# A change to a kernel

A Trainium2 kernel in raw Bass. Each change is traced through the code before it is run; then its result is given, and at the end why.

## The inputs

The reference program's inputs, by name, type and shape:

~~~text
x: float32 [32, 64, 256]
ctx_1024: float32 [32, 64, 128]
fside_BxSx2_0: float32 [32, 64, 2]
L0_xattn_Wq: float32 [256, 256]
L0_xattn_Wkv: float32 [128, 512]
L0_xattn_Wout: float32 [256, 256]
L0_xattn_bout: float32 [256]
L0_ffn_gamma: float32 [256]
L0_ffn_beta: float32 [256]
L0_ffn_mu: float32 [256, 16, 128]
L0_ffn_scale: float32 [1]
L0_ffn_W1: float32 [16, 256, 64]
L0_ffn_b1: float32 [16, 64]
L0_ffn_W2: float32 [16, 64, 256]
L0_ffn_b2: float32 [16, 256]
~~~

## The kernel

This version passes the check below. Parts that the changes do not touch are left out, as marked.

~~~python
import concourse.bass as bass
from concourse import mybir
from contextlib import ExitStack
F32 = mybir.dt.float32
F32R = mybir.dt.float32r
ALU = mybir.AluOpType
ACT = mybir.ActivationFunctionType
AX = mybir.AxisListType
P = 128
BATCH, SEQ, DIM, CDIM = 32, 64, 256, 128
TILES = BATCH * SEQ // P
KD = DIM // P
HEADS, HD = 32, 8
EXPERTS, SLOTS, HID = 16, 128, 64
ES = EXPERTS * SLOTS
AHEAD = 4
BANK = 512
LN_EPS = 1e-5
L2_EPS = 1e-12
ROPE_FREQ = (1.0, 0.01)
SAFE = 80.0
GROUPS = 4
HC = HID + 1
VC = HD + 1
VBUF = 3
NQ = 4
LATE = 5
def wait(eng, sem, value):
    if isinstance(value, int) and value <= 0:
        return
    eng.wait_ge(sem, value)
def build(nc, x, ctx_in, pos, Wq, Wkv, Wout, bout, gamma, beta, mu, scale, W1, b1, W2, b2, out):
    ctx = ExitStack()
    with ctx:
        def sb(name, *shape, dt=F32):
            return ctx.enter_context(nc.sbuf_tensor(name, list(shape), dt))
        def split(name, *shape):
            return sb(name + "_h", *shape, dt=F32R), sb(name + "_l", *shape, dt=F32R)
        def sem(name):
            return ctx.enter_context(nc.semaphore(name))
        ident = sb("ident", P, P)
        ones = sb("ones", P, P)
        wqkv = split("wqkv", P, KD + 2, DIM)
# ... lines 44 to 61 left out
        hmask = sb("hmask", P, 4)
        hmask_g = sb("hmask_g", P, 16)
        xa = sb("xa", P, TILES, DIM)
        ctile = sb("ctile", P, TILES, CDIM)
        st1 = sb("st1", P, TILES, 6)
        ln1 = sb("ln1", P, 8, TILES)
        xl = sb("xl", P, 2, DIM)
        xn = sb("xn", P, 2, DIM)
        xT = split("xT", P, 3, P)
        ra = sb("ra", P, 64, 8)
        rb = sb("rb", P, 64, 8)
        qkr = sb("qkr", P, 2, DIM)
        qT = sb("qT", P, 2, P)
        kT = sb("kT", P, 2, 4, P)
# ... lines 76 to 94 left out
        bank = [ctx.enter_context(nc.psum_tensor(f"bank{i}", [P, BANK], F32)) for i in range(8)]
# ... lines 96 to 100 left out
        mu_loaded = sem("mu_loaded")
        w12_loaded = sem("w12_loaded")
        wb_loaded = sem("wb_loaded")
        ctx_loaded = [sem("ctx_loaded0"), sem("ctx_loaded1")]
        bout_loaded = sem("bout_loaded")
        ident_step = sem("ident_step")
        consts_pool = sem("consts_pool")
# ... lines 108 to 114 left out
        muss_clamped = sem("muss_clamped")
# ... lines 116 to 118 left out
        rb_ready = sem("rb_ready")
# ... lines 120 to 134 left out
        xT_filled = sem("xT_filled")
        xT_split = sem("xT_split")
        xT_ready = sem("xT_ready")
        qk_filled = sem("qk_filled")
        v_filled = sem("v_filled")
        ropeab_done = sem("ropeab_done")
        qk_roped = sem("qk_roped")
        v_ready = sem("v_ready")
        q_filled = sem("q_filled")
        k_filled = sem("k_filled")
        q_ready = sem("q_ready")
        k0_ready = sem("k0_ready")
        k1_ready = sem("k1_ready")
# ... lines 148 to 153 left out
        pT_ready = sem("pT_ready")
# ... lines 155 to 158 left out
        oT_ready = sem("oT_ready")
        a_filled = sem("a_filled")
        x1_ready = sem("x1_ready")
# ... lines 162 to 200 left out
        ctx_d = ctx_in.rearrange("b s d -> (b s) d").rearrange("(t p) d -> p t d", p=P)
        pos_d = pos.rearrange("b s c -> (b s) c").rearrange("(t p) c -> p t c", p=P)
        out_d = out.rearrange("b s d -> (b s) d").rearrange("(t p) d -> p t d", p=P)
        def row(v, n):
            return v.rearrange("(a d) -> a d", a=1).broadcast_to([P, n])
        PER = BANK // (2 * HC)
        HG = [range(i, min(i + PER, EXPERTS)) for i in range(0, EXPERTS, PER)]
        GG = [(HG[i][0], HG[min(i + 1, len(HG) - 1)][-1] + 1) for i in range(0, len(HG), 2)]
        LB = (0, 1, 2, 5)
        HB = (4, 5, 3)
        def flat(t):
            return t[:].rearrange("p a b -> p (a b)")
        wqkv_raw = flat(pT)[:, 0:(KD + 2) * DIM].rearrange("p (k n) -> p k n", n=DIM)
        w1_raw, w2_raw = w12_raw[:, 0, :], w12_raw[:, 1, :]
        musq = [flat(eb), w12_raw[:, 0, :]]
        mu_rb = flat(eb)
# ... lines 217 to 221 left out
        XW = EXPERTS * 2 * HC
# ... lines 223 to 226 left out
        block = ctx.enter_context(nc.Block())
        @block.sync
        def _(sp):
            def load_ctx(i):
                n = TILES // 2
                sp.dma_start(ctile[:, n * i:n * i + n, :], ctx_d[:, n * i:n * i + n, :]).then_inc(ctx_loaded[i], 16)
            def store(t, p):
                sp.wait_ge(yo_ready, t + 1)
                sp.dma_start(out_d[:, t, :], yo[:, p, :]).then_inc(stored[p], 16)
            sp.dma_start(xa[:, 0:AHEAD, :], x_d[:, 0:AHEAD, :]).then_inc(x_loaded[0], 16)
            load_ctx(0)
            sp.dma_start(wqkv_raw[:, 0:KD, :], Wq.rearrange("(k p) n -> p k n", p=P)).then_inc(wqkv_loaded, 16)
            sp.dma_start(wqkv_raw[:, KD:KD + 2, :], Wkv.rearrange("p (k n) -> p k n", k=2)).then_inc(wqkv_loaded, 16)
            sp.dma_start(posb[:], pos_d).then_inc(pos_loaded, 16)
            sp.dma_start(xa[:, AHEAD:TILES, :], x_d[:, AHEAD:TILES, :]).then_inc(x_loaded[1], 16)
            sp.dma_start(scaleb[:], row(scale, 1)).then_inc(small_loaded, 16)
            sp.dma_start(boutb[:], row(bout, DIM)).then_inc(bout_loaded, 16)
            load_ctx(1)
            for k in range(KD):
                sp.dma_start(w1_raw[:, k * 1024:(k + 1) * 1024].rearrange("p (e h) -> p e h", h=HID),
                             W1[:, k * P:(k + 1) * P, :].rearrange("e p h -> p e h")).then_inc(w12_loaded, 16)
            sp.dma_start(w2_raw.rearrange("p (k d) -> p k d", d=DIM),
                         W2.rearrange("e h d -> (e h) d").rearrange("(k p) d -> p k d", p=P)).then_inc(w12_loaded, 16)
            sp.dma_start(wo[:], Wout.rearrange("(k p) n -> p k n", p=P)).then_inc(wo_loaded, 16)
            sp.dma_start(mu_raw[:], mu.rearrange("(k p) e s -> p k (e s)", p=P)).then_inc(mu_loaded, 16)
            sp.wait_ge(mu_ready, NQ * KD)
            sp.dma_start(b1b.rearrange("p e h -> p (e h)"), row(b1.rearrange("e h -> (e h)"), EXPERTS * HID))\
                .then_inc(wb_loaded, 16)
            sp.dma_start(b2s[:], b2).then_inc(wb_loaded, 16)
            sp.dma_start(gammab, row(gamma, DIM)).then_inc(wb_loaded, 16)
            sp.dma_start(betab, row(beta, DIM)).then_inc(wb_loaded, 16)
            with sp.Fori(0, TILES // 2) as i:
                for p in range(2):
                    store(i * 2 + p, p)
            for p in range(2):
                sp.wait_ge(stored[p], 16 * TILES // 2)
        @block.gpsimd
        def _(pool):
            g = nc.gpsimd
            g.memset(ident[:], 0.0).then_inc(ident_step, 1)
            pool.wait_ge(ident_step, 1)
            g.affine_select(out=ident[:], in_=ident[:], compare_op=ALU.not_equal, fill=1.0, base=0,
# ... lines 269 to 273 left out
            def rsqrt(a, r, tmp, step, base):
                n = r.shape[1]
                g.tensor_tensor(tmp[0], a, mhalf[:, 0:n], ALU.pow).then_inc(step, 1)
                g.tensor_tensor(tmp[2], a, mhalf[:, 0:n], ALU.mult).then_inc(step, 1)
                pool.wait_ge(step, base + 1)
                g.tensor_tensor(tmp[1], tmp[0], tmp[0], ALU.mult).then_inc(step, 1)
                pool.wait_ge(step, base + 3)
                g.tensor_tensor(tmp[1], tmp[1], tmp[2], ALU.mult).then_inc(step, 1)
                pool.wait_ge(step, base + 4)
                g.tensor_tensor(tmp[1], tmp[1], threehalf[:, 0:n], ALU.add).then_inc(step, 1)
                pool.wait_ge(step, base + 5)
                return g.tensor_tensor(r, tmp[0], tmp[1], ALU.mult)
            def norm_x(t):
                wait(pool, xT_filled, t - 1)
                g.tensor_scalar(xn[:, t % 2, :], xa[:, t, :], ln1[:, 4, t].unsqueeze(1), ln1[:, 6, t].unsqueeze(1),
                                ALU.subtract, ALU.mult).then_inc(xn_ready, 1)
                if t == 0:
                    pool.wait_ge(bout_loaded, 16)
                g.tensor_tensor(xa[:, t, :], xa[:, t, :], boutb[:], ALU.add).then_inc(xb_ready, 1)
            def rope_sums(t):
                pool.wait_ge(ropeab_done, t * 2 + 2)
                wait(pool, q_filled, t)
                for e in range(2):
                    g.tensor_tensor(qkr[:].rearrange("p a (n e) -> p (a n) e", e=2)[:, :, e],
                                    ra[:].rearrange("p h (c e) -> p (h c) e", e=2)[:, :, e],
                                    rb[:].rearrange("p h (c e) -> p (h c) e", e=2)[:, :, 1 - e],
                                    ALU.add).then_inc(qk_roped, 1)
            def deviations(L, t0, t1, step, base, done):
                rsqrt(L[:, 5, t0:t1], L[:, 6, t0:t1], (L[:, 1, t0:t1], L[:, 3, t0:t1], L[:, 7, t0:t1]), step, base)\
                    .then_inc(done, 1)
            def split_pool(raw, halves, base, done):
                high, low = halves
                g.tensor_copy(high, raw).then_inc(split_step, 1)
                pool.wait_ge(split_step, base + 1)
                g.tensor_tensor(low, raw, high.bitcast(F32), ALU.subtract).then_inc(done, 1)
            def split_w(j):
                raw, halves, c = (w1_raw, w1, j) if j < NQ else (w2_raw, w2, j - NQ)
                if j == 0:
                    pool.wait_ge(w12_loaded, 48)
                cols = slice(c * BANK, (c + 1) * BANK)
                split_pool(raw[:, cols], [flat(h)[:, cols] for h in halves], j, w12_ready)
            def square_mu(c):
                if c == 0:
                    pool.wait_ge(mu_loaded, 16)
                cols = slice(c * BANK, (c + 1) * BANK)
                for k in range(KD):
                    g.tensor_tensor(musq[k][:, cols], mu_raw[:, k, cols], mu_raw[:, k, cols], ALU.mult)\
                        .then_inc(musq_ready, 1)
                pool.wait_ge(musq_ready, c * 3 + 2)
                g.tensor_tensor(musq[0][:, cols], musq[0][:, cols], musq[1][:, cols], ALU.add).then_inc(musq_ready, 1)
            def mu_norms():
                pool.wait_ge(muss_clamped, NQ)
                R = [mu_r[:, i, :] for i in range(5)]
                rsqrt(R[0], R[1], (R[2], R[3], R[4]), mur_step, 0).then_inc(mur_ready, 1)
            def clear_xw():
                g.memset(w12f[:, 0:XW], 0.0).then_inc(xw_step, 1)
                pool.wait_ge(xw_step, 1)
                for b in range(2):
                    g.memset(xw[64 * b:64 * b + 64, :, b * HC + HID:b * HC + HC], 1.0).then_inc(xw_const, 1)
                pool.wait_ge(xw_const, 2)
            def scale_mu(c, k):
                if k == 0:
                    pool.wait_ge(rb_ready, c + 1)
                cols, n = slice(c * BANK, (c + 1) * BANK), c * KD + k
                g.tensor_tensor(mu_raw[:, k, cols], mu_raw[:, k, cols], mu_rb[:, cols], ALU.mult)\
                    .then_inc(muscale_step, 1)
                pool.wait_ge(muscale_step, n + 1)
                split_pool(mu_raw[:, k, cols], [h[:, k, cols] for h in mun], 2 * NQ + n, mu_ready)
            def step(s, *work):
                if s + 1 < TILES:
                    rope_sums(s + 1)
                if s + 3 < TILES:
                    norm_x(s + 3)
                for what, at in work:
                    what(*at)
# ... lines 349 to 373 left out
            def affine(t, p):
                pool.wait_ge(z_ready, t + 1)
                g.tensor_tensor(xl[:, p, :], xl[:, p, :], gammab, ALU.mult).then_inc(aff_step, 1)
                pool.wait_ge(aff_step, t + 1)
                g.tensor_tensor(xl[:, p, :], xl[:, p, :], betab, ALU.add).then_inc(xl_ready, 1)
            def row_scale(t, p):
                s = sm2[:, p, :]
                pool.wait_ge(ss_clamped, t + 1)
                rsqrt(s[:, 0:1], s[:, 3:4], (s[:, 1:2], s[:, 2:3], s[:, 4:5]), rn_step, t * 6).then_inc(rn_step, 1)
                pool.wait_ge(rn_step, t * 6 + 6)
                wait(pool, e_ready, (t - 1) * 4)
                g.tensor_tensor(rn[:, p:p + 1], s[:, 3:4], scaleb[:], ALU.mult).then_inc(rn_ready, 1)
# ... lines 386 to 402 left out
        def _(act):
            a = nc.scalar
            act.wait_ge(wqkv_loaded, 32)
            a.copy(flat(wqkv[0]), flat(wqkv_raw)).then_inc(wqkv_step, 1)
            act.wait_ge(ang_ready, 1)
            a.activation(ang[:], ang[:], ACT.Sin).then_inc(sin_ready, 1)
            def exp_group(t, gr):
                act.wait_ge(sub_done, t * 4 + gr + 1)
                g = pb[:, t % 2, gr].rearrange("p h k -> p (h k)")
                a.activation(g, g, ACT.Exp, scale=HD ** -0.5).then_inc(p_ready, 1)
            def pT_copy(t, gr):
                act.wait_ge(pT_filled, t * 4 + gr + 1)
                if gr == 0:
                    wait(act, o_filled, t)
                a.copy(pT[:, 4 * gr:4 * gr + 4, :].rearrange("p a b -> p (a b)"), bank[6 + gr % 2][:])\
                    .then_inc(pT_ready, 1)
            def v_copy(t):
                act.wait_ge(v_filled, t + 1)
                wait(act, o_filled, t - VBUF + 1)
                for b in range(2):
                    for j in range(2):
                        src = bank[6][64 * b:64 * b + 64, 0:DIM].rearrange(
                            "p (n j d) -> p n j d", j=2, d=HD)[:, :, j, :]
                        a.copy(vw[64 * j:64 * j + 64, t % VBUF, b, :, j * VC:j * VC + HD], src).then_inc(v_ready, 1)
            def q_copy(t):
                act.wait_ge(q_filled, t + 1)
                wait(act, s_filled, t * 4)
                a.copy(qT[:], bank[6][:, DIM:2 * DIM].rearrange("p (j n) -> p j n", j=2)).then_inc(q_ready, 1)
            def k1_copy(t):
                for j in range(4):
                    a.activation(kT[:, 1, j, :], bank[7][:, 3 * P:4 * P], ACT.Copy, scale=hmask[:, j:j + 1])\
                        .then_inc(k1_ready, 1)
            def oT_copy(t, b=5):
                act.wait_ge(onT_filled, t + 1)
                a.copy(oT[:], bank[b][:, 0:DIM]).then_inc(oT_ready, 1)
            def xT_high(t):
                act.wait_ge(xT_filled, t + 1)
                a.copy(flat(xT[0]), bank[7][:, 0:3 * P]).then_inc(xT_split, 1)
            def rb_copy(c):
                act.wait_ge(rb_filled, c + 1)
                a.copy(mu_rb[:, c * BANK:(c + 1) * BANK], bank[7][:]).then_inc(rb_ready, 1)
            def step(s, norms=None):
                if s >= 1:
                    pT_copy(s - 1, 3)
                if s + 1 < TILES:
                    v_copy(s + 1)
                else:
                    act.wait_ge(w12_ready, 2 * NQ)
                    sumsq(0, 0)
                exp_group(s, 0)
                if s + 2 < TILES:
                    xT_high(s + 2)
                exp_group(s, 1)
                if norms is not None:
                    rb_copy(norms)
                if s + 1 < TILES:
                    q_copy(s + 1)
                    k1_copy(s + 1)
                pT_copy(s, 0)
                exp_group(s, 2)
                pT_copy(s, 1)
                if s >= 1:
                    oT_copy(s - 1)
                exp_group(s, 3)
                pT_copy(s, 2)
            def sumsq(t, p):
                act.wait_ge(xl_ready, t + 1)
                a.activation(sq, xl[:, p, :], ACT.Square, accum_out=ss[:, p:p + 1]).then_inc(ss_ready, 1)
            def slot_exps(t, p, chunks=range(4)):
                if 0 in chunks:
                    act.wait_ge(rn_ready, t + 1)
                    wait(act, es_ready, t)
                for c in chunks:
                    act.wait_ge(l_filled, t * 4 + c + 1)
                    a.activation(eb[:, 4 * c:4 * c + 4, :].rearrange("p a b -> p (a b)"), bank[LB[c]][:], ACT.Exp,
                                 scale=rn[:, p:p + 1], bias=nshift[:]).then_inc(e_ready, 1)
            def eT_copy(t, groups):
                for gr in groups:
                    act.wait_ge(eT_filled, t * 4 + gr + 1)
                    a.copy(eT[:, 4 * gr:4 * gr + 4, :].rearrange("p a b -> p (a b)"),
                           bank[(6, 7, 0, 1)[gr]][:]).then_inc(eT_act, 1)
            def gelus(t):
                for i, (e0, e1) in enumerate(GG):
                    act.wait_ge(hn_ready, t * len(HG) + min(2 * i + 2, len(HG)))
                    a.activation(hb[:, e0:e1], hb[:, e0:e1], ACT.Gelu).then_inc(h_ready, 1)
            def gT_high(t):
                for c in range(2):
                    act.wait_ge(g_filled, t * 2 + c + 1)
                    a.copy(gT[0][:, 4 * c:4 * c + 4, :].rearrange("p a b -> p (a b)"), bank[(6, 3)[c]][:])\
                        .then_inc(gT_split, 1)
            def ffn_step(s, p, last=False, sums=True):
                eT_copy(s, range(4) if last else (0, 2))
                gelus(s)
                if not last:
                    slot_exps(s + 1, 1 - p)
                gT_high(s)
                if sums:
                    sumsq(s + 2, p)
# ... lines 501 to 521 left out
        def _(dve):
# ... lines 523 to 528 left out
            def moments(st, L, t0, t1, var_scale, var_bias, step, base, done):
                L = [L[:, i, t0:t1] for i in range(8)]
# ... lines 531 to 537 left out
                dve.wait_ge(step, base + 5)
                v.tensor_scalar(L[3], L[3], DIM / 4.0, None, ALU.mult).then_inc(step, 1)
                dve.wait_ge(step, base + 6)
                v.tensor_tensor(L[2], L[2], L[3], ALU.add).then_inc(step, 1)
# ... lines 542 to 548 left out
            PI = 3.141592653589793
            PI32 = 3.1415925
            TURN_HI, ROUND = 6.28125, 12582912.0
            TURN_LO = 2 * PI - TURN_HI
            dve.wait_ge(pos_loaded, 16)
            for f in range(2):
                v.tensor_scalar(ang[:, 1, :, :, f], posb[:], ROPE_FREQ[f], None, ALU.mult).then_inc(ang_step, 1)
            dve.wait_ge(ang_step, 2)
            v.tensor_scalar(ang[:, 0], ang[:, 1], PI / 2, None, ALU.add).then_inc(ang_step, 1)
            dve.wait_ge(ang_step, 3)
            v.tensor_scalar(turns[:], ang[:], 1 / (2 * PI), ROUND, ALU.mult, ALU.add).then_inc(ang_step, 1)
            dve.wait_ge(ang_step, 4)
            v.tensor_scalar(turns[:], turns[:], ROUND, None, ALU.subtract).then_inc(ang_step, 1)
            dve.wait_ge(ang_step, 5)
            af, tf = (z[:].rearrange("p a t c f -> p (a t c f)") for z in (ang, turns))
# ... lines 564 to 568 left out
            dve.wait_ge(ang_step, 7)
            v.tensor_scalar(af, af, PI32, -PI32, ALU.min, ALU.max).then_inc(ang_ready, 1)
            def xT_low(t):
                dve.wait_ge(xT_split, t + 1)
                v.tensor_tensor(flat(xT[1]), bank[7][:, 0:3 * P], flat(xT[0]).bitcast(F32), ALU.subtract)\
                    .then_inc(xT_ready, 1)
            def rope_products(t):
                dve.wait_ge(qk_filled, t + 1)
                src = bank[4][:].rearrange("p (h c) -> p h c", c=8)
                v.tensor_tensor(ra[:], src, cosb[:, t, :].unsqueeze(1).broadcast_to([P, 64, 8]), ALU.mult)\
                    .then_inc(ropeab_done, 1)
                v.tensor_tensor(rb[:], src, sinb[:, t, :].unsqueeze(1).broadcast_to([P, 64, 8]), ALU.mult)\
                    .then_inc(ropeab_done, 1)
            def k_copy(t):
                dve.wait_ge(k_filled, t + 1)
                wait(dve, oT_ready, t - 1)
                v.tensor_tensor(kT[:, 0], bank[5][:, DIM:DIM + P].unsqueeze(1).broadcast_to([P, 4, P]),
                                hmask[:].unsqueeze(2).broadcast_to([P, 4, P]), ALU.mult).then_inc(k0_ready, 1)
            def softmax_max(t, gr):
                dve.wait_ge(s_filled, t * 4 + gr + 1)
                v.reduce_max(mx[:, gr, :], bank[gr][:].rearrange("p (h k) -> p h k", k=SEQ), AX.X)\
                    .then_inc(max_done, 1)
            def softmax_sub(t, gr):
                dve.wait_ge(max_done, t * 4 + gr + 1)
                v.tensor_tensor(pb[:, t % 2, gr], bank[gr][:].rearrange("p (h k) -> p h k", k=SEQ),
                                mx[:, gr, :].unsqueeze(2).broadcast_to([P, 8, SEQ]), ALU.subtract)\
                    .then_inc(sub_done, 1)
            def normalise(t):
                dve.wait_ge(o_filled, t + 1)
                o = bank[4][:, 0:HEADS * VC].rearrange("p (h c) -> p h c", c=VC)
                v.reciprocal(rc[:], o[:, :, HD]).then_inc(rc_done, 1)
                dve.wait_ge(rc_done, t + 1)
                v.tensor_tensor(on[:].rearrange("p (h d) -> p h d", d=HD), o[:, :, 0:HD],
                                rc[:].unsqueeze(2).broadcast_to([P, HEADS, HD]), ALU.mult).then_inc(on_ready, 1)
            def residual(t, b=5):
                dve.wait_ge(a_filled, t + 1)
                dve.wait_ge(xb_ready, t + 1)
                v.tensor_tensor(xa[:, t, :], bank[b][:, 0:DIM], xa[:, t, :], ALU.add).then_inc(x1_ready, 1)
            def stats(t):
                dve.wait_ge(x1_ready, t + 1)
                v.bn_stats(st2[:, t, :], xa[:, t, :]).then_inc(st2_ready, 1)
            def mu_clamp(q):
                dve.wait_ge(muss_ready, q + 1)
                v.tensor_scalar(mu_r[:, 0, 4 * q:4 * q + 4], bank[7][:, 3 * P:3 * P + 4], L2_EPS * L2_EPS, None, ALU.max)\
                    .then_inc(muss_clamped, 1)
            def step(s, norms=None):
                if s + 1 < TILES:
                    rope_products(s + 1)
                softmax_max(s, 0)
                softmax_sub(s, 0)
                if s + 1 == TILES:
                    xlT_copy(0, 6)
                    clamp(0, 0)
                if s >= 2:
                    residual(s - 2)
                softmax_max(s, 1)
                softmax_sub(s, 1)
                if s + 2 < TILES:
                    xT_low(s + 2)
                if norms is not None:
                    mu_clamp(norms)
                softmax_max(s, 2)
                softmax_sub(s, 2)
                if s >= 1:
                    normalise(s - 1)
                softmax_max(s, 3)
                softmax_sub(s, 3)
                if s + 1 < TILES:
                    k_copy(s + 1)
                if s >= 2:
                    stats(s - 2)
            def center(t, p):
                wait(dve, xlT_filled, t - 1)
                v.tensor_scalar(xl[:, p, :], xa[:, t, :], ln2[:, 4, t].unsqueeze(1), ln2[:, 6, t].unsqueeze(1),
                                ALU.subtract, ALU.mult).then_inc(z_ready, 1)
            def clamp(t, p):
                dve.wait_ge(ss_ready, t + 1)
                wait(dve, rn_ready, t - 1)
                v.tensor_scalar(sm2[:, p, 0:1], ss[:, p:p + 1], L2_EPS * L2_EPS, None, ALU.max)\
                    .then_inc(ss_clamped, 1)
            def xlT_copy(t, b=2):
                dve.wait_ge(xlT_filled, t + 1)
                v.tensor_copy(flat(xlT[0]), bank[b][:, 0:DIM]).then_inc(xlT_split, 1)
                dve.wait_ge(xlT_split, t + 1)
                v.tensor_tensor(flat(xlT[1]), bank[b][:, 0:DIM], flat(xlT[0]).bitcast(F32), ALU.subtract)\
                    .then_inc(xlT_ready, 1)
# ... lines 655 to 659 left out
            for e in range(2):
# ... lines 661 to 664 left out
                v.tensor_scalar(dst.rearrange("p t c f -> p (t c) f"), ang[:, 1].rearrange("p t c f -> p (t c) f"),
                                1.0 - 2.0 * e, None, ALU.mult).then_inc(rope_ready, 1)
            dve.wait_ge(x_loaded[1], 16)
            for t in range(AHEAD, AHEAD + 6):
# ... lines 669 to 701 left out
            def xw_copy(t):
                for c in range(2):
                    dve.wait_ge(xw_filled, t * 2 + c + 1)
                    for b in range(2):
                        rows = slice(64 * b, 64 * b + 64)
                        v.tensor_tensor(xw[rows, 8 * c:8 * c + 8, b * HC:b * HC + HID],
                                        bank[2 + c][rows].rearrange("p (e h) -> p e h", h=HID),
                                        b1b[rows, 8 * c:8 * c + 8, :], ALU.add).then_inc(xw_ready, 1)
            def eT_copy(t, gr):
                dve.wait_ge(eT_filled, t * 4 + gr + 1)
                v.tensor_copy(eT[:, 4 * gr:4 * gr + 4, :].rearrange("p a b -> p (a b)"), bank[(6, 7, 0, 1)[gr]][:])\
                    .then_inc(eT_dve, 1)
            def sums(t, p):
                wait(dve, esT_filled, t)
                dve.wait_ge(e_ready, t * 4 + 4)
                v.reduce_sum(es[:], eb[:], AX.X).then_inc(es_ready, 1)
                dve.wait_ge(es_ready, t + 1)
                v.reduce_sum(rs[:, p, 0:1], es[:], AX.X).then_inc(rs_step, 1)
                dve.wait_ge(rs_step, t * 2 + 1)
                v.reciprocal(rs[:, p, 1:2], rs[:, p, 0:1]).then_inc(rs_step, 1)
            def hidden(t, last):
                for i, gr in enumerate(HG):
                    if i == 3 and not last:
                        eT_copy(t, 3)
                    n, e0 = len(gr), gr[0]
                    dve.wait_ge(h_filled, t * len(HG) + i + 1)
                    src = bank[HB[i % 3]][:, 0:n * 2 * HC].rearrange("p (n b c) -> p n b c", b=2, c=HC)
                    v.reciprocal(rh[:, e0:e0 + n, :], src[:, :, :, HID]).then_inc(rh_done, 1)
                    dve.wait_ge(rh_done, t * len(HG) + i + 1)
                    v.tensor_tensor(hb[:, e0:e0 + n], src[:, :, :, 0:HID],
                                    rh[:, e0:e0 + n, :].unsqueeze(3).broadcast_to([P, n, 2, HID]),
                                    ALU.mult).then_inc(hn_ready, 1)
            def gT_low(t):
                dve.wait_ge(esT_filled, t + 1)
                v.tensor_copy(esT[:], bank[7][0:EXPERTS, 0:P]).then_inc(esT_ready, 1)
                for c in range(2):
                    high, low = (h[:, 4 * c:4 * c + 4, :].rearrange("p a b -> p (a b)") for h in gT)
                    dve.wait_ge(gT_split, t * 2 + c + 1)
                    v.tensor_tensor(low, bank[(6, 3)[c]][:], high.bitcast(F32), ALU.subtract).then_inc(gT_ready, 1)
            def finish(t, p):
                dve.wait_ge(y_filled, t + 1)
                dve.wait_ge(rs_step, t * 2 + 2)
                if not isinstance(t, int) or t >= 2:
                    dve.wait_ge(stored[p], (t - p) * 8)
                v.scalar_tensor_tensor(out=yo[:, p, :], in0=bank[4][:, 0:DIM], scalar=rs[:, p, 1:2], in1=xa[:, t, :],
                                       op0=ALU.mult, op1=ALU.add).then_inc(yo_ready, 1)
# ... lines 748 to 781 left out
        def _(pe):
            mm = nc.tensor.matmul
            pe.wait_ge(consts_pool, 4)
            def mm3(o, a, b, first=True, last=True):
                mm(o, a[1], b[0], start=first, stop=False)
                mm(o, a[0], b[1], start=False, stop=False)
                return mm(o, a[0], b[0], start=False, stop=last)
            def transpose_x(t):
                pe.wait_ge(xn_ready, t + 1)
                pe.wait_ge(ctx_loaded[t // 8], 16)
                if t == 1:
                    pe.wait_ge(xT_ready, 1)
                wait(pe, pT_ready, (t - 2) * 4)
                for k in range(KD):
                    nc.tensor.transpose(bank[7][:, k * P:(k + 1) * P], xn[:, t % 2, k * P:(k + 1) * P], ident[:])
                nc.tensor.transpose(bank[7][:, 2 * P:3 * P], ctile[:, t, :], ident[:]).then_inc(xT_filled, 1)
            def project_qk(t):
                pe.wait_ge(xT_ready, t + 1)
                if t <= 2:
                    wait(pe, ropeab_done, t * 2)
                wait(pe, on_ready, t - 2)
                for k in range(KD):
                    mm3(bank[4][:, 0:DIM], [h[:, k, :] for h in xT], [h[:, k, :] for h in wqkv],
                        first=(k == 0), last=(k == KD - 1))
                mm3(bank[4][:, DIM:2 * DIM], [h[:, KD, :] for h in xT], [h[:, KD, :] for h in wqkv])\
                    .then_inc(qk_filled, 1)
            def project_v(t):
                wait(pe, pT_ready, (t - 1) * 4 - 1)
                if t == 1:
                    pe.wait_ge(v_ready, 4)
                mm3(bank[6][:, 0:DIM], [h[:, KD, :] for h in xT], [h[:, KD + 1, :] for h in wqkv])\
                    .then_inc(v_filled, 1)
            def transpose_kq(t):
                pe.wait_ge(qk_roped, t * 2 + 2)
                wait(pe, x1_ready, t - 2)
                if t == 1:
                    pe.wait_ge(k0_ready, 1)
                nc.tensor.transpose(bank[5][:, DIM:DIM + P], qkr[:, 1, 0:P], ident[:]).then_inc(k_filled, 1)
                pe.wait_ge(v_ready, t * 4 + 4)
                for j in range(2):
                    nc.tensor.transpose(bank[6][:, (2 + j) * P:(3 + j) * P], qkr[:, 0, j * P:(j + 1) * P], ident[:])
                pe.wait_ge(xT_ready, min(t + 2, TILES))
                if 4 <= t < 4 + NQ:
                    pe.wait_ge(muss_clamped, t - 3)
                if 9 <= t < 9 + NQ:
                    pe.wait_ge(rb_ready, t - 8)
                nc.tensor.transpose(bank[7][:, 3 * P:4 * P], qkr[:, 1, P:2 * P], ident[:]).then_inc(q_filled, 1)
            def logits(t):
                pe.wait_ge(q_ready, t + 1)
                pe.wait_ge(k0_ready, t + 1)
                pe.wait_ge(k1_ready, t * 4 + 4)
                wait(pe, sub_done, t * 4)
                for half in range(2):
                    for b in range(2):
                        for g in range(GROUPS):
                            rows, cols = slice(32 * g, 32 * g + 32), slice(64 * b, 64 * b + 64)
                            m = mm(bank[g][cols, 256 * half:256 * half + 256].rearrange("p (j n) -> p j n", j=4),
                                   qT[rows, half, cols], kT[rows, half, :, cols], start=True, stop=True)
                            if half and b:
                                m.then_inc(s_filled, 1)
            def transpose_p(t, gr):
                pe.wait_ge(p_ready, t * 4 + gr + 1)
                if gr == 0:
                    pe.wait_ge(q_ready, min(t + 2, TILES))
                    if t + 1 == TILES:
                        pe.wait_ge(xlT_ready, 1)
                if gr == 1:
                    pe.wait_ge(xT_ready, min(t + 3, TILES))
                    pe.wait_ge(k1_ready, min(t + 2, TILES) * 4)
                if gr >= 2:
                    pe.wait_ge(pT_ready, t * 4 + gr - 1)
                for i in range(4):
                    m = nc.tensor.transpose(bank[6 + gr % 2][:, i * P:(i + 1) * P],
                                            pb[:, t % 2, gr, 2 * i:2 * i + 2, :].rearrange("p h k -> p (h k)"),
                                            ident[:])
                m.then_inc(pT_filled, 1)
            def attend(t, g0):
                pe.wait_ge(pT_ready, t * 4 + g0 + 2)
                if g0 == 0:
                    pe.wait_ge(v_ready, t * 4 + 4)
                    pe.wait_ge(ropeab_done, min(t + 3, TILES) * 2)
                    wait(pe, on_ready, t)
                for g in (g0, g0 + 1):
                    for half in range(2):
                        for r in range(2):
                            n = (half * GROUPS + g) * 2 + r
                            for b in range(2):
                                m = mm(bank[4][64 * b:64 * b + 64, n * 2 * VC:(n + 1) * 2 * VC],
                                       pT[:, 4 * g + 2 * half + r, 64 * b:64 * b + 64], vw[:, t % VBUF, b, n, :],
                                       start=True, stop=True)
                if g0:
                    m.then_inc(o_filled, 1)
            def transpose_o(t, b=5):
                pe.wait_ge(on_ready, t + 1)
                if t + 1 == TILES:
                    pe.wait_ge(xlT_ready, 1)
                for k in range(KD):
                    m = nc.tensor.transpose(bank[b][:, k * P:(k + 1) * P], on[:, k * P:(k + 1) * P], ident[:])
                m.then_inc(onT_filled, 1)
            def project_out(t, b=5):
                pe.wait_ge(oT_ready, t + 1)
                for k in range(KD):
                    m = mm(bank[b][:, 0:DIM], oT[:, k * P:(k + 1) * P], wo[:, k, :], start=(k == 0), stop=(k == KD - 1))
                m.then_inc(a_filled, 1)
            def mu_sums(q):
                pe.wait_ge(musq_ready, q * 3 + 3)
                for e in range(4):
                    c = 4 * q + e
                    m = mm(bank[7][:, 3 * P + e:3 * P + e + 1], musq[0][:, c * SLOTS:(c + 1) * SLOTS], ones[:, 0:1],
                           start=True, stop=True)
                m.then_inc(muss_ready, 1)
            def spread_norms(c):
                pe.wait_ge(mur_ready, 1)
                pe.wait_ge(xT_ready, 8 + c + 3)
                for e in range(4):
                    m = mm(bank[7][:, e * SLOTS:(e + 1) * SLOTS],
                           mu_r[:, 1, 4 * c + e].unsqueeze(1).broadcast_to([P, P]), ident[:], start=True, stop=True)
                m.then_inc(rb_filled, 1)
            def step(s):
                logits(s)
                if s >= 1:
                    transpose_p(s - 1, 3)
                if s + 1 < TILES:
                    project_v(s + 1)
                else:
                    pe.wait_ge(pT_ready, s * 4 - 1)
                    transpose_xl(0, 0, 6)
                if s >= 2:
                    if s == 2:
                        pe.wait_ge(wo_loaded, 16)
                    project_out(s - 2)
                if s >= 1:
                    pe.wait_ge(pT_ready, s * 4)
                if 3 <= s < 3 + NQ:
                    mu_sums(s - 3)
                if s + 2 < TILES:
                    transpose_x(s + 2)
                if s >= 1:
                    attend(s - 1, 0)
                if 8 <= s < 8 + NQ:
                    spread_norms(s - 8)
                if s + 1 < TILES:
                    transpose_kq(s + 1)
                if s >= 1:
                    attend(s - 1, 2)
                if s + 1 == TILES:
                    pe.wait_ge(mu_ready, NQ * KD)
                transpose_p(s, 0)
                if s + 1 == TILES:
                    pe.wait_ge(sub_done, s * 4 + 1)
                    slot_logits(0, (0,))
                transpose_p(s, 1)
                if s >= 1:
                    transpose_o(s - 1)
                if s + 2 < TILES:
                    project_qk(s + 2)
                if s + 1 == TILES:
                    pe.wait_ge(sub_done, s * 4 + 2)
                    slot_logits(0, (1,))
                transpose_p(s, 2)
            def transpose_xl(t, p, b=2):
                pe.wait_ge(xl_ready, t + 1)
                wait(pe, xw_ready, t * 4 - 2)
                for k in range(KD):
                    m = nc.tensor.transpose(bank[b][:, k * P:(k + 1) * P], xl[:, p, k * P:(k + 1) * P], ident[:])
                m.then_inc(xlT_filled, 1)
            def slot_logits(t, chunks=range(4)):
                pe.wait_ge(xlT_ready, t + 1)
                for c in chunks:
                    if c < 2:
                        wait(pe, (eT_act, eT_dve)[c], (t * 2, t * 2 - 1)[c])
                    elif c == 3:
                        wait(pe, hn_ready, (t - 1) * len(HG) + 5)
                    for k in range(KD):
                        m = mm3(bank[LB[c]][:], [h[:, k, :] for h in xlT],
                                [h[:, k, c * BANK:(c + 1) * BANK] for h in mun], first=(k == 0), last=(k == KD - 1))
                    m.then_inc(l_filled, 1)
            def expand(t):
                pe.wait_ge(e_ready, t * 4 + 3)
                for c in range(2):
                    for k in range(KD):
                        m = mm3(bank[2 + c][:], [h[:, k, :] for h in xlT],
                                [h[:, k, c * BANK:(c + 1) * BANK] for h in w1], first=(k == 0), last=(k == KD - 1))
                    m.then_inc(xw_filled, 1)
            def transpose_e(t):
                for gr in range(4):
                    pe.wait_ge(e_ready, t * 4 + gr + 1)
                    for i in range(4):
                        m = nc.tensor.transpose(bank[(6, 7, 0, 1)[gr]][:, i * P:(i + 1) * P], eb[:, 4 * gr + i, :],
                                                ident[:])
                    m.then_inc(eT_filled, 1)
            def dispatch(t):
                pe.wait_ge(xw_ready, t * 4 + 4)
                for i, gr in enumerate(HG):
                    if i == 0:
                        wait(pe, yo_ready, t)
                    if i >= 3:
                        pe.wait_ge(hn_ready, t * len(HG) + i - 2)
                    for n, e in enumerate(gr):
                        m = mm(bank[HB[i % 3]][:, n * 2 * HC:(n + 1) * 2 * HC], eb[:, e, :], xw[:, e, :],
                               start=True, stop=True)
                    m.then_inc(h_filled, 1)
# ... lines 984 to 997 left out
            def contract(t):
                pe.wait_ge(esT_ready, t + 1)
                mm(bank[4][:, 0:DIM], esT[:], b2s[:], start=True, stop=False)
                for i in range(EXPERTS // 2):
                    pe.wait_ge(gT_ready, t * 2 + i // 4 + 1)
                    m = mm3(bank[4][:, 0:DIM], [h[:, i, :] for h in gT], [h[:, i, :] for h in w2],
                            first=False, last=(i == EXPERTS // 2 - 1))
                m.then_inc(y_filled, 1)
# ... lines 1006 to 1048 left out
_INS = ['x', 'ctx_1024', 'fside_BxSx2_0', 'L0_xattn_Wq', 'L0_xattn_Wkv', 'L0_xattn_Wout', 'L0_xattn_bout',
        'L0_ffn_gamma', 'L0_ffn_beta', 'L0_ffn_mu', 'L0_ffn_scale', 'L0_ffn_W1', 'L0_ffn_b1', 'L0_ffn_W2',
        'L0_ffn_b2']
def kernel(**inputs):
# ... lines 1053 to 1058 left out
    for name in _INS:
        a = _np.ascontiguousarray(inputs[name])
        arrays[f"in_{name}"] = a
        args.append(nc.dram_tensor(f"in_{name}", a.shape, _mybir.dt.from_np(a.dtype), kind="ExternalInput").ap())
    out = nc.dram_tensor("out", (BATCH, SEQ, DIM), F32, kind="ExternalOutput").ap()
# ... lines 1064 to 1067 left out
~~~

## The check

Each version is built for the chip and then run in the instruction-level simulator with its race detector on. The run must end, and the outputs must be finite and agree with the reference within bounds. A version can fail by a data race, a semaphore race, a deadlock, NaN or inf, wrong values, a read of memory that it has not written, or a refusal by the build. The simulator fills memory that was never written with NaN and refuses most reads of bytes that still belong to an earlier tile.

## Change 1, to the kernel above

~~~diff
--- before.py
+++ after.py
@@ -430,7 +430,7 @@
                 a.copy(qT[:], bank[6][:, DIM:2 * DIM].rearrange("p (j n) -> p j n", j=2)).then_inc(q_ready, 1)
             def k1_copy(t):
                 for j in range(4):
-                    a.activation(kT[:, 1, j, :], bank[7][:, 3 * P:4 * P], ACT.Copy, scale=hmask[:, j:j + 1])\
+                    a.activation(kT[:, 1, j, :], bank[5][:, 3 * P:4 * P], ACT.Copy, scale=hmask[:, j:j + 1])\
                         .then_inc(k1_ready, 1)
             def oT_copy(t, b=5):
                 act.wait_ge(onT_filled, t + 1)
@@ -440,29 +440,29 @@
                 a.copy(flat(xT[0]), bank[7][:, 0:3 * P]).then_inc(xT_split, 1)
             def rb_copy(c):
                 act.wait_ge(rb_filled, c + 1)
-                a.copy(mu_rb[:, c * BANK:(c + 1) * BANK], bank[7][:]).then_inc(rb_ready, 1)
+                a.copy(mu_rb[:, c * BANK:(c + 1) * BANK], bank[6][:]).then_inc(rb_ready, 1)
             def step(s, norms=None):
                 if s >= 1:
                     pT_copy(s - 1, 3)
+                if norms is not None:
+                    rb_copy(norms)
+                exp_group(s, 0)
+                if s + 2 < TILES:
+                    xT_high(s + 2)
                 if s + 1 < TILES:
                     v_copy(s + 1)
                 else:
                     act.wait_ge(w12_ready, 2 * NQ)
                     sumsq(0, 0)
-                exp_group(s, 0)
-                if s + 2 < TILES:
-                    xT_high(s + 2)
                 exp_group(s, 1)
-                if norms is not None:
-                    rb_copy(norms)
                 if s + 1 < TILES:
                     q_copy(s + 1)
                     k1_copy(s + 1)
                 pT_copy(s, 0)
                 exp_group(s, 2)
-                pT_copy(s, 1)
                 if s >= 1:
                     oT_copy(s - 1)
+                pT_copy(s, 1)
                 exp_group(s, 3)
                 pT_copy(s, 2)
             def sumsq(t, p):
@@ -581,8 +581,7 @@
                     .then_inc(ropeab_done, 1)
             def k_copy(t):
                 dve.wait_ge(k_filled, t + 1)
-                wait(dve, oT_ready, t - 1)
-                v.tensor_tensor(kT[:, 0], bank[5][:, DIM:DIM + P].unsqueeze(1).broadcast_to([P, 4, P]),
+                v.tensor_tensor(kT[:, 0], bank[4][:, 3 * P:4 * P].unsqueeze(1).broadcast_to([P, 4, P]),
                                 hmask[:].unsqueeze(2).broadcast_to([P, 4, P]), ALU.mult).then_inc(k0_ready, 1)
             def softmax_max(t, gr):
                 dve.wait_ge(s_filled, t * 4 + gr + 1)
@@ -619,9 +618,9 @@
                 if s + 1 == TILES:
                     xlT_copy(0, 6)
                     clamp(0, 0)
+                softmax_max(s, 1)
                 if s >= 2:
                     residual(s - 2)
-                softmax_max(s, 1)
                 softmax_sub(s, 1)
                 if s + 2 < TILES:
                     xT_low(s + 2)
@@ -631,10 +630,10 @@
                 softmax_sub(s, 2)
                 if s >= 1:
                     normalise(s - 1)
+                if s + 1 < TILES:
+                    k_copy(s + 1)
                 softmax_max(s, 3)
                 softmax_sub(s, 3)
-                if s + 1 < TILES:
-                    k_copy(s + 1)
                 if s >= 2:
                     stats(s - 2)
             def center(t, p):
@@ -800,6 +799,7 @@
                 if t <= 2:
                     wait(pe, ropeab_done, t * 2)
                 wait(pe, on_ready, t - 2)
+                wait(pe, k0_ready, t)
                 for k in range(KD):
                     mm3(bank[4][:, 0:DIM], [h[:, k, :] for h in xT], [h[:, k, :] for h in wqkv],
                         first=(k == 0), last=(k == KD - 1))
@@ -813,19 +813,16 @@
                     .then_inc(v_filled, 1)
             def transpose_kq(t):
                 pe.wait_ge(qk_roped, t * 2 + 2)
+                if t == 0:
+                    pe.wait_ge(ropeab_done, 2)
+                nc.tensor.transpose(bank[4][:, 3 * P:4 * P], qkr[:, 1, 0:P], ident[:]).then_inc(k_filled, 1)
                 wait(pe, x1_ready, t - 2)
-                if t == 1:
-                    pe.wait_ge(k0_ready, 1)
-                nc.tensor.transpose(bank[5][:, DIM:DIM + P], qkr[:, 1, 0:P], ident[:]).then_inc(k_filled, 1)
+                nc.tensor.transpose(bank[5][:, 3 * P:4 * P], qkr[:, 1, P:2 * P], ident[:])
                 pe.wait_ge(v_ready, t * 4 + 4)
                 for j in range(2):
-                    nc.tensor.transpose(bank[6][:, (2 + j) * P:(3 + j) * P], qkr[:, 0, j * P:(j + 1) * P], ident[:])
-                pe.wait_ge(xT_ready, min(t + 2, TILES))
-                if 4 <= t < 4 + NQ:
-                    pe.wait_ge(muss_clamped, t - 3)
-                if 9 <= t < 9 + NQ:
-                    pe.wait_ge(rb_ready, t - 8)
-                nc.tensor.transpose(bank[7][:, 3 * P:4 * P], qkr[:, 1, P:2 * P], ident[:]).then_inc(q_filled, 1)
+                    m = nc.tensor.transpose(bank[6][:, (2 + j) * P:(3 + j) * P], qkr[:, 0, j * P:(j + 1) * P],
+                                            ident[:])
+                m.then_inc(q_filled, 1)
             def logits(t):
                 pe.wait_ge(q_ready, t + 1)
                 pe.wait_ge(k0_ready, t + 1)
@@ -847,7 +844,8 @@
                         pe.wait_ge(xlT_ready, 1)
                 if gr == 1:
                     pe.wait_ge(xT_ready, min(t + 3, TILES))
-                    pe.wait_ge(k1_ready, min(t + 2, TILES) * 4)
+                    if 3 <= t < 3 + NQ:
+                        pe.wait_ge(muss_clamped, t - 2)
                 if gr >= 2:
                     pe.wait_ge(pT_ready, t * 4 + gr - 1)
                 for i in range(4):
@@ -873,6 +871,8 @@
                     m.then_inc(o_filled, 1)
             def transpose_o(t, b=5):
                 pe.wait_ge(on_ready, t + 1)
+                pe.wait_ge(k1_ready, min(t + 3, TILES) * 4)
+                wait(pe, x1_ready, t - 1 if b == 5 else 0)
                 if t + 1 == TILES:
                     pe.wait_ge(xlT_ready, 1)
                 for k in range(KD):
@@ -892,20 +892,17 @@
                 m.then_inc(muss_ready, 1)
             def spread_norms(c):
                 pe.wait_ge(mur_ready, 1)
-                pe.wait_ge(xT_ready, 8 + c + 3)
+                pe.wait_ge(pT_ready, (8 + c) * 4 - 1)
                 for e in range(4):
-                    m = mm(bank[7][:, e * SLOTS:(e + 1) * SLOTS],
+                    m = mm(bank[6][:, e * SLOTS:(e + 1) * SLOTS],
                            mu_r[:, 1, 4 * c + e].unsqueeze(1).broadcast_to([P, P]), ident[:], start=True, stop=True)
                 m.then_inc(rb_filled, 1)
             def step(s):
                 logits(s)
                 if s >= 1:
                     transpose_p(s - 1, 3)
-                if s + 1 < TILES:
-                    project_v(s + 1)
-                else:
-                    pe.wait_ge(pT_ready, s * 4 - 1)
-                    transpose_xl(0, 0, 6)
+                if 8 <= s < 8 + NQ:
+                    spread_norms(s - 8)
                 if s >= 2:
                     if s == 2:
                         pe.wait_ge(wo_loaded, 16)
@@ -916,10 +913,15 @@
                     mu_sums(s - 3)
                 if s + 2 < TILES:
                     transpose_x(s + 2)
+                if 8 <= s < 8 + NQ:
+                    pe.wait_ge(rb_ready, s - 7)
+                if s + 1 < TILES:
+                    project_v(s + 1)
+                else:
+                    pe.wait_ge(pT_ready, s * 4 - 1)
+                    transpose_xl(0, 0, 6)
                 if s >= 1:
                     attend(s - 1, 0)
-                if 8 <= s < 8 + NQ:
-                    spread_norms(s - 8)
                 if s + 1 < TILES:
                     transpose_kq(s + 1)
                 if s >= 1:
~~~

### Trace

1. The diff, hunk by hunk.
 - `k1_copy`: source moves from bank 7 to bank 5, columns 384:512.
 - `rb_copy` and ACT `step`: source moves from bank 7 to bank 6. `rb_copy` goes ahead of `exp_group(s, 0)`, `v_copy(s + 1)` goes behind `xT_high(s + 2)`, and `oT_copy` goes ahead of `pT_copy(s, 1)`.
 - `k_copy`: source moves from bank 5 256:384 to bank 4 384:512, and the `oT_ready` wait goes.
 - DVE `step`: `softmax_max(s, 1)` goes ahead of `residual`; `k_copy` goes behind `normalise`.
 - `project_qk`: gains `wait(pe, k0_ready, t)`.
 - `transpose_kq`: new banks 4 and 5. The bank 7 waits go, and `q_filled` sits on the last bank 6 transpose.
 - `transpose_p` gr 1: `muss_clamped` replaces `k1_ready`.
 - `transpose_o`: gains `k1_ready` and `x1_ready` waits.
 - `spread_norms` and PE `step`: bank 6, issued earlier. `project_v(s + 1)` moves behind `transpose_x(s + 2)` and a `rb_ready` wait.

2. Bank 5 and `k1_copy`. Could the bank be read while TensorE writes it? `transpose_kq(s + 1)` first waits for `x1_ready` s - 1, the count after `residual(s - 2)`. `k1_copy(s + 1)` follows `q_copy`, which waits for `q_filled`. The Trainium skill's TensorE page says matmuls start and complete in program order, so the bank 5 transpose is finished by then. `transpose_o(s - 1)` waits for `k1_ready` (s + 2)*4, the count after `k1_copy(s + 1)`; for s = 1 that is 12. The final value is min(18, 16)*4 = 64, which 16 tiles of 4 copies reach. `project_out(s - 2)` follows `logits(s)`, which waits for `k1_ready` s*4 + 4. The bank is guarded.

3. Bank 4 and `k_copy`. `attend` writes columns 0:288 and the new transpose 384:512, but the same bank is at stake, since the PSUM page counts a collision by bank and quadrant. Can `k_copy(s + 1)` read during `attend(s - 1, 2)`? On DVE it now follows `normalise(s - 1)`, which waits for `o_filled` s, and that is raised by the last matmul of `attend(s - 1, 2)`. The next writer, `project_qk(s + 2)`, waits for `k0_ready` s + 2, the count of this `k_copy`. At s = 0 there is no `attend`. Before the transpose, `qk_roped` t*2 + 2 follows the pool's wait on `ropeab_done` t*2 + 2, so the `rope_products` reads have ended. In the prologue, `project_qk(1)` now waits for `k0_ready` 1; whether `transpose_kq(0)` precedes it lies in left-out lines.

4. Bank 6 and `spread_norms`. At s = 8, c = 0 the wait is `pT_ready` 31, the count after `pT_copy(7, 2)`, the last reader of bank 6. `rb_copy(0)` waits for `rb_filled` 1, and on ACT needs only `pT_copy(7, 3)` ahead of it, whose transposes PE has already issued. PE then waits for `rb_ready` 1 before `project_v(9)` writes bank 6. At s = 11 the values are 43 and 4. No cycle shows. The pool's call of `mu_norms` is in left-out lines.

5. Bank 7. With `k1_copy` gone, its writers in PE `step` are the odd `transpose_p` groups, `mu_sums` and `transpose_x`. `mu_clamp(q)` reads 384:388. `transpose_p(t, 1)` waits for `muss_clamped` t - 2: at t = 3 that is 1, at t = 6 it is 4, matching `mu_sums(s - 3)`. `transpose_x(s + 2)` on the same bank is a further writer beside `mu_clamp`, but DVE runs `mu_clamp` after `xT_low(s + 2)`, which waits for `xT_split`, and so after `xT_filled`. That closes.

6. `project_v(s + 1)` behind `transpose_x(s + 2)`. Its operands are `[h[:, KD, :] for h in xT]`, chunk 2 of both halves. `xT = split("xT", P, 3, P)` has three chunks, two for x and one for the context, so it holds one tile and has no second slot. Who overwrites it? `xT_high(t)` does, with `a.copy(flat(xT[0]), bank[7][:, 0:3 * P])`, all 384 columns, and `xT_low(t)` does so for `xT[1]`. The question is what keeps `xT_high(s + 2)` behind `project_v(s + 1)`.

7. Before the change, two orders did it. PE issued `project_v(s + 1)` before `transpose_x(s + 2)`, so `xT_filled` s + 3 came after it. ACT also ran `v_copy(s + 1)`, with `act.wait_ge(v_filled, t + 1)`, before `xT_high(s + 2)`. Both are now reversed. At s = 0, PE issues `transpose_x(2)`, which raises `xT_filled` to 3, and then `project_v(1)`, which reads tile 1 in `xT`. ACT runs `exp_group(0, 0)`, then `xT_high(2)`, whose only wait is `xT_filled` 3, and only afterwards `v_copy(1)` with its wait for `v_filled` 2.

8. Could another wait close it? `exp_group(0, 0)` waits for `sub_done` 1, which DVE reaches from `s_filled`, raised in `logits(0)`; that precedes `project_v(1)` on PE. On DVE, `xT_low(2)` waits for `xT_split` 3, with softmax groups 0 and 1 before it, again fed by `logits(0)`. In later steps the same holds: at s = 7, `xT_high(9)` needs `xT_filled` 10, raised before `project_v(8)`, and `pT_copy(6, 3)`, whose source `transpose_p(6, 3)` is also earlier on PE. At s = 8, `project_v(9)` additionally sits behind a wait for `rb_ready`, which only delays the reader. The last trip with both calls is s = 13, `xT_high(15)` against `project_v(14)`. No semaphore leads from `project_v(s + 1)` to either writer.

9. So TensorE's reads of `xT[0][:, 2, :]` and `xT[1][:, 2, :]` are unordered against the ACT and DVE writes of the next tile in every step from 0 to 13. If the copy lands first, V of tile s + 1 is computed partly from tile s + 2's context, which would be finite wrong values; the race itself is there on any timing.

10. Remaining places. `oT_copy(s - 1)` before `pT_copy(s, 1)`: PE issues `transpose_p(s, 1)` and then `transpose_o(s - 1)`, and neither needs `pT_copy(s, 1)`, so no cycle shows. `rope_sums` waits for `q_filled` t, after all reads of `qkr`. `transpose_o(14)` waits for `x1_ready` 13 only, but its `on_ready` 15 comes from `normalise(14)`, later on DVE's strict FIFO than `residual(13)`.

11. The bank moves are guarded by the printed waits, leaving aside the unseen prologue. The fault met first is the unordered overwrite of single-buffered `xT`, present already in step 0, which the race detector should report before any output is compared. The forecast is a data race.

Verdict before the run: it fails with a data race (chance of passing: 4 in 100).

### Result

The version failed with a data race.

~~~text
RaceCondition: Single-core race (core 0)
WRITE(xT_h) without proper synchronization with prior op READ(xT_h) which is PE instruction #53, but this WRITE is only synchronized with PE instructions through #50.
Prior Instruction I-2437 :  PE Matmult out=[dt.float32@bank6_set:[[512, 128], [1, 256]]] in=[dt.float32r@wqkv_h_set+768:[[1024, 128], [1, 256]], dt.float32r@xT_h_set+256:[[384, 128], [1, 128]]] start_tensor_calc=False stop_tensor_calc=True tile_size=(128, 128) tile_position=(0, 0)  update:S[v_filled]++1
Current Instruction I-546 : ACT TensorCopy wait:S[xT_filled]>=3 out=[dt.float32r@xT_h_set:[[384, 128], [1, 384]]] in=[dt.float32@bank7_set:[[512, 128], [1, 384]]]  update:S[xT_split]++1
~~~

## Trying a fix

Step 7 found this: I-546 is `xT_high(2)`, waiting only for `xT_filled` 3; I-2437 is `project_v(1)`, reading `xT_h` at offset 256. `xT_high(t)` needs `v_filled` t; the wait also covers `xT_low` through `xT_split` and leaves the new PE order alone.

~~~diff
--- before.py
+++ after.py
@@ -438,4 +438,5 @@
             def xT_high(t):
                 act.wait_ge(xT_filled, t + 1)
+                wait(act, v_filled, t)
                 a.copy(flat(xT[0]), bank[7][:, 0:3 * P]).then_inc(xT_split, 1)
             def rb_copy(c):
~~~

The last matmul of `project_v(t - 1)` raises `v_filled` to t, so both halves of `xT` are read before `xT_high(t)` and `xT_low(t)` write. In step s, `project_v(s + 1)` needs only `pT_ready` s*4 - 1 and, for four steps, `rb_ready`, both served earlier on ACT, so no cycle appears. The remaining risk is the left-out prologue, where `xT_high(1)` now needs `project_v(0)` and `project_qk(1)` needs `k0_ready` 1. Chance of passing: 88 in 100.

The patched version passed the check.

The run confirms that the added wait ends the reported race and that the left-out prologue does not deadlock on it; the patched version was not run on a chip. The patch cures the fault and keeps the new PE order. It gives up any overlap of `xT_high(s + 2)` with `project_v(s + 1)`; a second `xT` slot could keep that. "needs only" is wrong: `project_v(1)` also waits for `v_ready` 4, and `transpose_x(s + 2)` ahead of it on PE has its own waits.

## Why change 1 failed

The deciding rule, from the message, is that a write must be synchronized with the prior read. Before the change, the issue order on PE and the wait in `v_copy` on ACT each gave that order. A chip is exposed too: the Trainium skill's architecture overview says engines run in parallel and synchronize only through semaphores. ACT could overwrite the operand before the matmul reads it. Not run on a chip.

The trace in hindsight. The forecast was right, by the real cause. Steps 6 and 7 decided it, and both hold.

Step 3 left the prologue order open, and step 4 the pool's call of `mu_norms`. The patched version touches neither and passed, so neither is a deadlock in the simulator. It also keeps the bank moves of steps 2 to 5, in which the check found no fault. The `xT_low` half of the race in step 9 is not named by the message; it follows from the code.

To carry over. When a reader is moved behind the instruction whose semaphore releases the next writer of a single-slot buffer, check whether any remaining wait orders that writer after the read. Check the writer's own queue as well, since a reordered wait there may have been the second guard.
